# A change to a kernel

A Trainium2 kernel in raw Bass. Each change is traced through the code before it is run; then its result is given, and at the end why.

## The kernel

This version passes the check below. Parts that the changes do not touch are left out, as marked.

~~~python
import numpy as np
import concourse.bass as bass
from concourse import mybir
from contextlib import ExitStack
F32 = mybir.dt.float32
F32R = mybir.dt.float32r
BF16 = mybir.dt.bfloat16
F16 = mybir.dt.float16
I32 = mybir.dt.int32
U32 = mybir.dt.uint32
U8 = mybir.dt.uint8
ALU = mybir.AluOpType
ACT = mybir.ActivationFunctionType
AX = mybir.AxisListType
P = 128
N = 4096
D = 512
H = 8
DK = D // H
# ... lines 20 to 22 left out
CD = D // P
CF = F // P
QT = 64
T = N // QT
HP = H // 2
VW = 2 * DK + 1
KVW = D + HP * VW
G = 512
NG = N // G
TG = G // P
TQ = G // QT
BYTES = QT // 8
WORDS = BYTES // 4
KVX = KVW + T * WORDS
RF = 256
NF = N // RF
TF = RF // P
CK = 2
KEYS = CK * P
MASKED = -8e9
RESET = 1e30
BANK = 512
HB = BANK // KEYS
U = HP // HB
NB = 6
ROUNDS = (T * (N // KEYS) + NB - 1) // NB
IMAX = (ROUNDS + 2) * NB
B = N // P
CELL = B
# ... lines 52 to 55 left out
W = SPAN // P
WIDE = W + CELL
BLOCKS = (ROUNDS * NB + NB + ITEMS - 1) // ITEMS
FILL = -(-(BLOCKS * SPAN + WIDE) // (2 * P)) * 2
DUMP = FILL * P
REC_K, REC_NONE, REC = 0, CK, 2 * CK
def wait_alone(engine, passed, *waits):
# ... lines 63 to 69 stand in the diff
        ps = lambda name, shape: ctx.enter_context(nc.psum_tensor(f"qkv_{name}", shape, F32))
        with ExitStack() as loaded:
            raw = lambda name, cols: loaded.enter_context(nc.sbuf_tensor(f"qkv_{name}", [P, CD, cols], F32))
# ... lines 73 to 78 left out
        bq = sb("bq", [P, CD])
        bk = sb("bk", [QT, D])
        bk_parts = sb("bk_parts", [QT, D], F32R)
# ... lines 82 to 102 stand in the diff
        gf = sb("gf", [P, T])
        cum = sb("cum", [P, T])
        place = sb("place", [P, TQ])
        filled = sb("filled", [P, TQ])
        index = sb("index", [P, T], I32)
        end = sb("end", [T, 1])
# ... lines 109 to 111 left out
        room = adj[:, :, :, :].rearrange("p n b q -> p (n b q)").bitcast(F32)
        part = lambda n, cols: room[:, n * WIDE:n * WIDE + cols]
        cells = room[:, 0:2 * WIDE].rearrange("p (w k) -> p w k", k=2)
        low = [part(2 + n, WIDE) for n in range(2)]
# ... lines 116 to 126 stand in the diff
        w_in = [sem(f"w_in_{n}") for n in "qkv"]
        b_in, c_in = sem("b_in"), sem("c_in")
        early_in, zero_set = sem("early_in"), sem("zero_set")
        x_in = [sem(f"x_in_{b}") for b in range(2)]
# ... lines 131 to 137 stand in the diff
        w_high_done, w_low_done = sem("w_high_done"), sem("w_low_done")
        x_first = [sem(f"x_first_{b}") for b in range(2)]
        x_high_done, x_low_done = sem("x_high_done"), sem("x_low_done")
        adj_in = [sem(f"adj_in_{b}") for b in range(ADJ)]
        own_in = sem("own_in")
        own_done, flag_done = sem("own_done"), sem("flag_done")
        pairs_done, fours_done, bits_done = (sem(f"{name}_done") for name in ("pairs", "fours", "bits"))
        bits_out = sem("bits_out")
        cnt_done = sem("cnt_done")
        base_done = sem("base_done")
        placed = sem("placed")
# ... lines 149 to 155 stand in the diff
        passed = sem("passed")
        block = ctx.enter_context(nc.Block())
# ... lines 158 to 167 stand in the diff
                sp.dma_start(w[n][:, :, :], a[name].rearrange("(c p) o -> p c o", p=P)).then_inc(w_in[n], 16)
            for t in range(T):
                if t >= ADJ:
                    wait_alone(sp, passed, (flag_done, t - ADJ + 1))
                sp.dma_start(adj[:, t % ADJ, :, :], a["adj_tab"][t * N:(t + 1) * N, :].rearrange("(p b) q -> p b q", b=B))\
                    .then_inc(adj_in[t % ADJ], 16)
                if t == ADJ - 1:
                    sp.wait_ge(zeroed, 1)
                    for n in range(4):
                        sp.dma_start(cell_tab[n * (DUMP // 4):(n + 1) * (DUMP // 4), :].rearrange("(p f) a -> p (f a)", p=P),
# ... lines 178 to 184 stand in the diff
            with sp.Fori(0, count) as k:
                wait_alone(sp, passed, (cells_free, k + 1))
                sp.dma_start(cells[:, 0:W, :], cell_tab[bass.ds(k * SPAN, SPAN), :].rearrange("(p f) a -> p f a", p=P))\
# ... lines 188 to 191 left out
                wait_alone(sp, passed, (rec_done, k + 1))
                sp.dma_start(rec_tab[bass.ds(k * (SPAN // CK), SPAN // CK), :].rearrange("(p f) r -> p (f r)", p=P),
                             rec[:, :, :].rearrange("p f r -> p (f r)")).then_inc(rec_out, 16)
            for b in range(2):
                sp.wait_ge(q_out[b], 16 * NG // 2)
                sp.wait_ge(kv_out[b], 16 * NG // 2)
            sp.wait_ge(bits_out, 16)
        @block.gpsimd
        def _(pool):
            pool.dma_start(own_half[:, :, :], a["own_half"].rearrange("p (t h) -> p t h", h=2)).then_inc(own_in, 16)
            pool.dma_start(bq[:, :], a["bq"]).then_inc(b_in, 16)
            for row in (0, 32):
                pool.dma_start(bk[row:row + 1, :], a["bk"].rearrange("(a o) -> a o", a=1)).then_inc(b_in, 16)
            pool.memset(q[0][:, :, :, :], 0.0).then_inc(zeroed, 1)
            for b in range(2):
                for c in range(HP):
                    at = D + c * VW + DK
                    pool.memset(kv[b][:, :, at:at + 1], 1.0).then_inc(zeroed, 1)
            pool.wait_ge(zeros_out, 16 * 4)
            def scatter(n):
                wait_alone(pool, passed, (placed, n + 1))
                for t in range(n * TQ, (n + 1) * TQ):
                    pool.indirect_dma_start(out=cell_tab, out_offset=bass.IndirectOffsetOnAxis(ap=index[:, t:t + 1].bitcast(U32), axis=0),
                                            in_=word[:, t, :], in_offset=None).then_inc(scattered, 16)
            def load(g):
                wait_alone(pool, passed, (kv_sum, (g - 1) * 2 * TG))
                pool.dma_start(x[g % 2][:, :, :], a["xT"][:, g * G:(g + 1) * G].rearrange("(c p) n -> p c n", p=P))\
                    .then_inc(x_in[g % 2], 16)
            def split(g):
                b = g % 2
                wait_alone(pool, passed, (x_high_done, g + 1))
                pool.tensor_tensor(x_low[b][:, :, :], x[b][:, :, :], x_high[b][:, :, :].bitcast(F32), ALU.subtract)\
# ... lines 224 to 252 stand in the diff
            PASSES = ((0, 0), (1, 0), (0, 1))
            weight_part = lambda n, k: (w_high[n][:, :, :], w_low[n][:, :, :])[k]
            row_part = lambda b, k: (x_high[b][:, :, :], x_low[b][:, :, :])[k]
            TERMS = [(i, l, k) for i in range(CD) for l, k in PASSES]
            def sums(n):
                pe.wait_ge(cnt_done, n + 1)
                tiles = slice(n * TQ, (n + 1) * TQ)
                at = n * 2 * TQ
# ... lines 261 to 271 stand in the diff
                if n in PAST:
                    items(PAST[n])
            def group(g):
                b = g % 2
                pe.wait_ge(x_low_done, g + 1)
                for c in range(CD):
# ... lines 278 to 280 left out
                    if g or c >= 2:
                        pe.wait_ge(q_done, g * CD + c - 1)
                    for i, l, k in TERMS:
                        mm = pe.matmul(q_ps[:, c % 2, :], weight_part(0, k)[:, i, c * P:(c + 1) * P], row_part(b, l)[:, i, :],
                                       start=(i, l, k) == TERMS[0], stop=(i, l, k) == TERMS[-1])
                    mm.then_inc(q_sum, 1)
                for t in range(TG):
                    for n in range(2):
# ... lines 289 to 296 left out
                        for i, l, k in TERMS:
                            mm = pe.matmul(kv_ps[:, at % 4, :], row_part(b, l)[:, i, t * P:(t + 1) * P], weight_part(1 + n, k)[:, i, :],
                                           start=(i, l, k) == TERMS[0], stop=n == 1 and (i, l, k) == TERMS[-1])
                        if n == 0:
                            mm = pe.matmul(kv_ps[:, at % 4, :], pick[:, :], bk_parts[:, :], start=False, stop=True)
                        mm.then_inc(kv_sum, 1)
# ... lines 303 to 305 left out
        def _(act):
# ... lines 307 to 313 left out
            def split(g):
# ... lines 315 to 318 left out
                act.activation(x_high[g % 2][:, :, :], x[g % 2][:, :, :], ACT.Copy).then_inc(x_high_done, 1)
            split(0)
            for n in range(3):
                act.wait_ge(w_in[n], 16)
                act.activation(w_high[n][:, :, :], w[n][:, :, :], ACT.Copy).then_inc(w_high_done, 1)
            split(1)
            act.wait_ge(bias_done, 1)
            act.wait_ge(b_in, 16 * 3)
            for row in (0, 32):
# ... lines 328 to 349 stand in the diff
                act.wait_ge(q_done, (g + 1) * CD)
                act.dma_start(q_tab[g * TQ * P:(g + 1) * TQ * P, :].rearrange("(t p) f -> p t f", p=P),
                              q[b][:, :, :, :].rearrange("p t c q -> p t (c q)")).then_inc(q_out[b], 16)
                if g and g + 1 < NG:
                    split(g + 1)
                if g >= 2:
# ... lines 356 to 367 stand in the diff
                    act.activation(both[:, :, 0:DK], heads[:, :, 0, :], ACT.Copy)
                    act.activation(both[:, :, DK + 1:VW], heads[:, :, 1, :], ACT.Copy).then_inc(kv_done, 1)
                act.wait_ge(kv_done, (g + 1) * 2 * TG)
# ... lines 371 to 378 stand in the diff
            at = 0
            def link(ins):
                nonlocal at
                at = at + 1
# ... lines 383 to 388 stand in the diff
            dve.tensor_copy(pick[32:33, :], ones[32:33, :]).then_inc(bias_done, 1)
            def split(g):
# ... lines 391 to 398 left out
            def add_own(t):
                dve.wait_ge(adj_in[t % ADJ], t // ADJ * 16 + 16)
                rows = adj[:, t % ADJ, :, :].rearrange("p b q -> p (b q)")
                for h in range(2):
# ... lines 403 to 424 stand in the diff
                link(dve.tensor_tensor(red[:, :, :], found[:, :, :], weight[:, :].unsqueeze(1).broadcast_to([P, TQ, B]), ALU.mult))
                link(dve.tensor_reduce(word[:, tiles, 0], red[:, :, 0:LOW], AX.X, ALU.add))
                link(dve.tensor_reduce(word[:, tiles, 1], red[:, :, LOW:B], AX.X, ALU.add))
                link(dve.tensor_tensor(word[:, tiles, 1], word[:, tiles, 1], cell[:, tiles], ALU.add))
            def starts(n):
                tiles = slice(n * TQ, (n + 1) * TQ)
# ... lines 431 to 443 left out
                dve.sem_inc(placed, 1)
# ... lines 445 to 451 left out
            dve.tensor_tensor(bk_parts[32:33, :], bk[32:33, :], bk_parts[32:33, :].bitcast(F32), ALU.subtract).then_inc(bias_done, 1)
            split(1)
            dve.wait_ge(c_in, 16 * len(CONSTS))
            for n in range(NG):
                for i in range(TQ):
# ... lines 457 to 461 left out
                    if n and i == TQ - 2:
                        starts(n - 1)
                marks(n)
# ... lines 465 to 472 stand in the diff
            link(dve.tensor_copy(rounds[:, 0:1], need[:, 0:1]))
            link(dve.tensor_scalar(rounds[:, 1:2], need[:, 0:1], -1.0, None, op0=ALU.add))
            link(dve.tensor_scalar(need[:, 1:2], need[:, 0:1], float(NB), float(NB), op0=ALU.mult, op1=ALU.add))
            link(dve.tensor_scalar(blk[:, :], iota_item[:, 0:IMAX:ITEMS], need[:, 1:2], None, op0=ALU.is_lt))
            link(dve.tensor_reduce(need[:, 1:2], blk[:, :], AX.X, ALU.add))
# ... lines 478 to 484 stand in the diff
                nonlocal at
                at = k * LINKS + links_from
# ... lines 487 to 496 left out
                lo, turn = 0, 0
                for step in (1, 2, 4, 8, 16):
# ... lines 499 to 505 left out
                    lo, turn = lo + step, 1 - turn
# ... lines 507 to 554 left out
                dve.sem_inc(rec_done, 1)
                dve.wait_ge(rec_out, k * 16 + 16)
                dve.sem_inc(cells_free, 1)
            with dve.Fori(0, count) as k:
                decode(k)
def attend(nc, kv, spread, q_tab, kv_tab, rec_tab, it_tile, it_reset, rounds, ctx_out, ident_in, which_in):
    with ExitStack() as ctx:
        sb = lambda name, shape, dt=F32: ctx.enter_context(nc.sbuf_tensor(f"att_{name}", shape, dt))
        ring = lambda name, n, shape, dt=F32: [sb(f"{name}_{b}", shape, dt) for b in range(n)]
        ps = lambda name, shape: ctx.enter_context(nc.psum_tensor(f"att_{name}", shape, F32))
        sem = lambda name: ctx.enter_context(nc.semaphore(f"att_{name}"))
        sems = lambda name, n: [sem(f"{name}_{b}") for b in range(n)]
        ident = sb("ident", [P, P])
        ident_b = sb("ident_b", [P, P], BF16)
        which = sb("which", [P, QT], I32)
# ... lines 570 to 575 stand in the diff
        s = ring("s", R2, [P, HP, KEYS])
        pT = sb("pT", [P, U, HB * CK, P])
        gmax = ring("gmax", NB, [P, HP])
# ... lines 579 to 582 left out
        orun = ring("orun", R3, [P, HP, DK + 1])
# ... lines 584 to 586 left out
        o_ps = ps("o_ps", [P, BANK])
        values_of = lambda m: o_ps[:, m * (DK + 1):(m + 1) * (DK + 1)]
# ... lines 589 to 595 stand in the diff
        max_done = sem("max_done")
        stat_done = sem("stat_done")
# ... lines 598 to 604 left out
        passed = sem("passed")
        block = ctx.enter_context(nc.Block())
        class Item:
            def __init__(self, k, b):
                self.k, self.b = k + b // NB, b % NB
                self.i = self.k * NB + self.b
                self.uses = self.k * 16 + 16
            def ahead(self, n):
                return Item(self.k, self.b + n)
            def reused(self, n):
                return not (isinstance(self.i, int) and self.i < n)
            def use(self, n):
                return self.k * (NB // n) + (self.b // n + 1)
        def each_step(engine, step, count):
            for b in range(NB):
                step(Item(0, b))
# ... lines 621 to 633 stand in the diff
                               (maskT_done, (it.i - NB + 1) * CK),
                               (kv_in[it.b], it.k * (16 * CK)))
                sp.dma_start(rec[it.b][:, :], rec_tab[bass.ds(it.i * P, P), :]).then_inc(rec_in[it.b], 16)
# ... lines 637 to 648 stand in the diff
                    store(Item(it.k - 1 if it.b == 0 else it.k, NB - 1 if it.b == 0 else it.b - 1))
                load_rec(it.ahead(REC_AHEAD))
# ... lines 651 to 653 left out
            for b in range(NB):
                load_rec(Item(0, b))
                if b == 1:
                    sp.dma_start(ident[:, :], ident_in).then_inc(const_in, 16)
                    sp.dma_start(which[:, :], which_in).then_inc(const_in, 16)
                if b < Q_AHEAD:
                    load_q(Item(0, b))
            for b in range(NB, REC_AHEAD):
                load_rec(Item(0, b))
# ... lines 663 to 669 stand in the diff
            for b in range(R3):
                wait_alone(sp, passed, (q_in[b], count * (NB // R3 * 16) + (16 * len(range(b, Q_AHEAD, R3)))))
        @block.gpsimd
        def _(pool):
            count = pool.value_load(rounds[0:1, 0:1], min_val=2, max_val=ROUNDS)
# ... lines 675 to 677 left out
            def load_kv(it):
                wait_alone(pool, passed, (rec_in[it.b], it.uses))
                if it.reused(NB):
                    wait_alone(pool, passed, (pv_done, (it.i - NB + 1) * U))
# ... lines 682 to 691 stand in the diff
        @block.tensor
        def _(pe):
            pe.wait_ge(const_in, 32)
            pe.wait_ge(init, 3)
            count = pe.value_load(rounds[0:1, 0:1], min_val=2, max_val=ROUNDS)
            def keysT(it, u):
                if u == 0:
                    pe.wait_ge(kv_in[it.b], it.uses * CK)
                if u or it.reused(1):
                    pe.wait_ge(tr_read, it.i * U + u)
                for n in range(HB * CK):
                    at, c = (u * HB + n // CK) * P, n % CK
                    mm = pe.transpose(tr_ps[:, n * P:(n + 1) * P], kv[it.b][:, c, at:at + P], ident[:, :])
                mm.then_inc(tr_done, 1)
            def scores(it):
                r = it.b % R2
                pe.wait_ge(maskT_done, (it.i + 1) * CK)
                pe.wait_ge(q_in[it.b % R3], it.use(R3) * 16)
# ... lines 710 to 717 left out
                for u in range(HB):
                    for j, n in ((0, 0), (1, 1), (0, 1), (1, 0)):
                        of, to, c = slice(j * DK, (j + 1) * DK), slice(n * QT, (n + 1) * QT), 2 * u + n
# ... lines 721 to 723 left out
                mm.then_inc(s_done, 1)
# ... lines 725 to 759 left out
        def _(act):
# ... lines 761 to 768 left out
            def probs(it):
# ... lines 770 to 772 left out
                act.activation(alpha[it.b][:, :], mdiff[it.b][:, :], ACT.Exp, scale=SCALE).then_inc(alpha_done, 1)
# ... lines 774 to 781 left out
            def probT(it, j):
# ... lines 783 to 785 left out
                act.activation(pT[:, j, :, :].rearrange("p c q -> p (c q)"), pT_ps[:, j, :], ACT.Copy).then_inc(pT_read, 1)
            def step(it):
# ... lines 788 to 798 left out
        def _(dve):
            dve.memset(mrun[NB - 1][:, :], 0.0).then_inc(init, 1)
            dve.memset(orun[R3 - 1][:, :, :], 0.0).then_inc(init, 1)
            dve.wait_ge(init, 2)
            dve.wait_ge(const_in, 32)
            dve.tensor_scalar(ident_b[:, :], ident[:, :], MASKED, None, op0=ALU.mult).then_inc(init, 1)
            count = dve.value_load(rounds[0:1, 0:1], min_val=2, max_val=ROUNDS)
            STAT, MASK, FADE = 3, CK, 1
            PER = STAT + MASK + FADE
            AHEAD = 3 * MASK + 2 * STAT
            def link(ins, at):
# ... lines 810 to 826 stand in the diff
                    dve.tensor_scalar(maskT[it.b % R2][:, c, :, :], hits[:, c, :].unsqueeze(1).broadcast_to([P, 2, QT]),
                                      0.0, rec[it.b][:, REC_NONE + c:REC_NONE + c + 1].bitcast(F32),
                                      op0=ALU.is_equal, op1=ALU.max).then_inc(maskT_done, 1)
            def stats(it, at):
                old, new = mrun[(it.b - 1) % NB][:, :], mrun[it.b][:, :]
                reset = it_reset[:, bass.ds(it.i, 1)]
                wait_alone(dve, passed, (s_done, it.i + 1))
# ... lines 834 to 839 left out
                dve.scalar_tensor_tensor(mdiff[it.b][:, :], old, reset, new, op0=ALU.add, op1=ALU.subtract).then_inc(chain, 1)
                link(dve.tensor_scalar(negm[it.b][:, :], new, -SCALE, None, op0=ALU.mult), at + 3)
                dve.sem_inc(stat_done, 1)
            def fade(it, at):
                old, new = orun[(it.b - 1) % R3], orun[it.b % R3]
                if it.reused(1):
# ... lines 846 to 852 stand in the diff
                new = orun[it.b % R3][:, :, :].rearrange("p m v -> p (m v)")
                dve.tensor_tensor(new, new, o_ps[:, 0:HP * (DK + 1)], ALU.add).then_inc(o_done, 1)
            def step(it):
# ... lines 856 to 860 left out
            for b in range(2):
                masks(Item(0, b), b * (MASK + STAT))
# ... lines 863 to 869 stand in the diff
        ps = lambda name, shape: ctx.enter_context(nc.psum_tensor(f"ff_{name}", shape, F32))
        ident = sb("ident", [P, P])
        high = [sb(f"high_{n}", [P, CD * D if n == 0 else CD * F], F32R) for n in range(3)]
        b1 = sb("b1", [P, CF])
        bv = sb("bv", [P, CD])
        BO, G1, BE1, B2, G2, BE2 = range(6)
        cx = sb("cx", [P, TF, 2, HP, DK + 1])
# ... lines 877 to 880 left out
        RING, LAG = 3, 2
# ... lines 882 to 888 left out
        zero = sb("zero", [P, 1])
# ... lines 890 to 893 left out
        c_in, cx_in, x_in, stored = sem("c_in"), sem("cx_in"), sem("x_in"), sem("stored")
# ... lines 895 to 909 left out
        passed = sem("passed")
        block = ctx.enter_context(nc.Block())
        first = lambda g: isinstance(g, int) and g == 0
# ... lines 913 to 930 left out
        def _(sp):
            rows = lambda ap, g: ap[bass.ds(g * RF, RF), :].rearrange("(t p) f -> p t f", p=P)
# ... lines 933 to 942 stand in the diff
                sp.dma_start(xr[:, :, :], rows(x_rows, g)).then_inc(x_in, 16)
            def store(g, b):
                wait_alone(sp, passed, (ob_done, (g + 1) * TF))
                sp.dma_start(rows(out, g), h1[b][:, :, :]).then_inc(stored, 16)
            load_cx(0)
            load_x(0)
            sp.dma_start(ident[:, :], ident_in).then_inc(c_in, 16)
            sp.dma_start(bv[:, :], b_v).then_inc(c_in, 16)
            sp.dma_start(b1[:, :], b_1).then_inc(c_in, 16)
            def step(g, b):
# ... lines 953 to 962 left out
        def _(pe):
            pe.wait_ge(c_in, 16 * 3)
            def transposes(g, kind, src):
                for n in range(TB):
# ... lines 967 to 974 left out
                    mm.then_inc(tr_done, 1)
# ... lines 976 to 1155 left out
                def link(ins):
                    nonlocal at
                    at = at + 1
                    ins.then_inc(chain, 1)
                    dve.wait_ge(chain, at)
# ... lines 1161 to 1212 left out
def layer(nc, a):
    dram = lambda name, shape, dt=F32: nc.dram_tensor(name, shape, dt, kind="Internal").ap()
    q_tab = dram("q_tab", [T * P, HP * QT])
# ... lines 1216 to 1226 stand in the diff
            vec = ahead.enter_context(nc.sbuf_tensor("vec", [P, 6, D], F32))
            w = [ahead.enter_context(nc.sbuf_tensor(f"w_{name}", [P, cols], F32)) for name, _, cols in sizes]
            kv = [ahead.enter_context(nc.sbuf_tensor(f"kv_{b}", [P, CK, KVX], F32)) for b in range(NB)]
        early = [(raw[:, :].rearrange("p (c o) -> p c o", c=c), a[name].rearrange("(c p) o -> p c o", p=P))
                 for raw, (name, c, _) in zip(w, sizes)]
        dst, src = early.pop()
# ... lines 1233 to 1239 stand in the diff
            for name, _, cols in sizes:
# ... lines 1241 to 1251 stand in the diff
    own = p[:, None] * B // QT == t[None, :]
    i = np.arange(8)
    bit = (i // 4 + i // 2 % 2 * 2 + i % 2 * 4)[:, None, None] + 8 * np.arange(4)[None, None, :]
    which = np.broadcast_to(np.uint32(1) << bit.astype(np.uint32), (8, WORDS, 4)).astype(np.uint32)
    return {
        "ident": np.eye(P, dtype=np.float32),
        "which": np.tile(which.reshape(-1).view(np.int32), (P, 1)),
        "iota_item": np.tile(np.arange(IMAX, dtype=np.float32), (P, 1)),
# ... lines 1260 to 1288 left out
~~~

## The check

Each version is built for the chip and then run in the instruction-level simulator with its race detector on. The run must end, and the outputs must be finite and agree with the reference within bounds. A version can fail by a data race, a semaphore race, a deadlock, NaN or inf, wrong values, a read of memory that it has not written, or a refusal by the build. The simulator fills memory that was never written with NaN and refuses most reads of bytes that still belong to an earlier tile.

## Change 1, to the kernel above

~~~diff
--- before.py
+++ after.py
@@ -63,7 +63,7 @@
     for semaphore, value in waits:
         engine.wait_ge(semaphore, value)
         engine.sem_inc(passed, 1)
-def project_and_list(nc, a, q_tab, kv_tab, cell_tab, rec_tab, it_tile, it_reset, rounds, early, zero):
+def project_and_list(nc, a, q_tab, kv_tab, cell_tab, rec_tab, it_tile, it_reset, it_last, rounds, early, zero):
     with ExitStack() as ctx:
         sb = lambda name, shape, dt=F32: ctx.enter_context(nc.sbuf_tensor(f"qkv_{name}", shape, dt))
         sem = lambda name: ctx.enter_context(nc.semaphore(f"qkv_{name}"))
@@ -82,21 +82,24 @@
         pick = sb("pick", [QT, P], F32R)
         q = [sb(f"q_{b}", [P, TQ, HP, QT]) for b in range(2)]
         kv = [sb(f"kv_{b}", [P, TG, KVW]) for b in range(2)]
-        flag = [sb(f"flag_{b}", [P, B, QT], BF16) for b in range(2)]
+        flag = [sb(f"flag_{b}", [P, B, QT], U8) for b in range(2)]
+        either = sb("either", [P, TQ, B], I32)
+        red = sb("red", [P, TQ, B])
+        found = sb("found", [P, TQ, B])
         ADJ = 4
         adj = sb("adj", [P, ADJ, B, QT], I32)
-        bits = sb("bits", [P, B, T, BYTES], U8)
+        bits = sb("bits", [P, B, T, WORDS], I32)
         own = sb("own", [P, T])
         own_half = sb("own_half", [P, T, 2])
         below = sb("below", [P, P])
         ident = sb("ident", [P, P])
         dump = sb("dump", [P, T])
+        zeros = sb("zeros", [P, 1])
         weight = sb("weight", [P, B])
         cell = sb("cell", [P, T])
         iota_item = sb("iota_item", [P, IMAX])
         ones = sb("ones", [P, P])
-        red = sb("red", [P, TQ, B])
-        found = sb("found", [P, TQ, B])
+        minus = sb("minus", [T, P])
         word = sb("word", [P, T, 2])
         cnt = sb("cnt", [P, T])
         gi = sb("gi", [P, T], I32)
@@ -116,11 +119,10 @@
         top = [part(4 + n, WIDE) for n in range(2)]
         since = [part(6 + n, WIDE) for n in range(2)]
         z = [part(8 + n, W) for n in range(8)]
-        past = room[0:T, 8 * WIDE:8 * WIDE + IMAX]
-        diag = room[0:T, 8 * WIDE + IMAX:8 * WIDE + IMAX + T]
-        rnd = room[:, 8 * WIDE + IMAX + T:8 * WIDE + IMAX + T + IMAX // NB]
+        past = room[0:T - 1, 8 * WIDE:8 * WIDE + 1 + IMAX]
+        diag = room[0:T, 9 * WIDE + IMAX:9 * WIDE + IMAX + T]
+        rnd = room[:, 9 * WIDE + IMAX + T:9 * WIDE + IMAX + T + IMAX // NB]
         rec = room[:, 16 * WIDE:16 * WIDE + REC * W // CK].bitcast(I32).rearrange("p (w r) -> p w r", r=REC)
-        it_f = it_tile[:, :].bitcast(F32)
         q_ps = ps("q_ps", [P, 2, G])
         kv_ps = ps("kv_ps", [P, 4, D])
         l_ps = ps("l_ps", [P, 2, BANK])
@@ -131,7 +133,7 @@
         q_out = [sem(f"q_out_{b}") for b in range(2)]
         kv_out = [sem(f"kv_out_{b}") for b in range(2)]
         zeroed = sem("zeroed")
-        zeros_out = sem("zeros_out")
+        zeros_out, zeros_set = sem("zeros_out"), sem("zeros_set")
         q_sum, q_done = sem("q_sum"), sem("q_done")
         kv_sum, kv_done = sem("kv_sum"), sem("kv_done")
         bias_done = sem("bias_done")
@@ -149,7 +151,6 @@
         scattered = sem("scattered")
         past_done, tile_sum, tile_read = sem("past_done"), sem("tile_sum"), sem("tile_read")
         counted = sem("counted")
-        it_done = sem("it_done")
         cells_free, cells_in = sem("cells_free"), sem("cells_in")
         rec_done, rec_out = sem("rec_done"), sem("rec_out")
         chain = sem("chain")
@@ -158,10 +159,9 @@
         CONSTS = ("own", "below", "ident", "dump", "weight", "cell", "iota_item")
         TILES = [(n, min(n + BANK, IMAX)) for n in range(0, IMAX, BANK)]
         CHUNKS = 3 * CD
-        SUMS = {10 * (n + 1) + (4 if n + 1 < NG else 2): n for n in range(NG)}
-        PAST = {85: 0, 86: 1, 89: 2}
-        PAST_READ = {88: 0, 90: 1, 92: 2}
-        FLAGS = [[t for t in range(T) if max(0, -(-(4 * t - 17) // 3)) == n] for n in range(NG * CHUNKS)]
+        SUMS = {10 * (n + 1) + (4 if n + 1 < NG else -1): n for n in range(NG)}
+        PAST = {82: 0, 83: 1, 85: 2, 86: 3, 88: 4, 89: 5}
+        PAST_READ = {83: 0, 84: 1, 86: 2, 87: 3, 89: 4, 90: 5}
         @block.sync
         def _(sp):
             for n, name in enumerate(("wqT", "wkT", "wvT")):
@@ -178,7 +178,7 @@
                                      q[0][:, :, :, :].rearrange("p t c q -> p (t c q)")[:, 0:FILL // 2]).then_inc(zeros_out, 16)
             sp.wait_ge(bits_done, T)
             sp.dma_start(kv_tab[:, KVW:KVX].bitcast(I32).rearrange("(p b) f -> p b f", b=B),
-                         bits[:, :, :, :].rearrange("p b t n -> p b (t n)").bitcast(I32)).then_inc(bits_out, 16)
+                         bits[:, :, :, :].rearrange("p b t n -> p b (t n)")).then_inc(bits_out, 16)
             sp.wait_ge(counted, 1)
             sp.wait_ge(scattered, 16 * T)
             count = sp.value_load(blocks[0:1, 0:1], min_val=1, max_val=BLOCKS)
@@ -224,29 +224,14 @@
                     .then_inc(x_low_done, 1)
             for g in range(2, NG):
                 load(g)
+                if g == NG - 1:
+                    scatter(g - 1)
                 split(g)
                 if g < NG - 1:
                     scatter(g - 2)
                 if g == NG - 2:
                     scatter(g - 1)
-            for n in range(NG - 2, NG):
-                scatter(n)
-            pool.wait_ge(tile_read, len(TILES))
-            pool.tensor_scalar(it_f, it_f, float(T - 1), None, op0=ALU.min).then_inc(it_done, 1)
-            pool.memset(it_reset[:, 0:1], 0.0).then_inc(it_done, 1)
-            pool.wait_ge(it_done, 2)
-            pool.tensor_tensor(it_reset[:, 1:IMAX], it_f[:, 1:IMAX], it_f[:, 0:IMAX - 1], ALU.subtract).then_inc(it_done, 1)
-            pool.wait_ge(it_done, 3)
-            pool.tensor_scalar(it_reset[:, :], it_reset[:, :], -RESET, None, op0=ALU.mult).then_inc(it_done, 1)
-            pool.tensor_scalar(it_tile[:, :], it_f, float(WORDS), None, op0=ALU.mult).then_inc(it_done, 1)
-            for b in range(2):
-                pool.wait_ge(q_out[b], 16 * NG // 2)
-                pool.wait_ge(kv_out[b], 16 * NG // 2)
-            pool.wait_ge(bits_done, T)
-            for buffer in zero:
-                pool.memset(buffer, 0.0).then_inc(zero_set, 1)
-            pool.wait_ge(zero_set, len(zero))
-            pool.wait_ge(it_done, 5)
+            scatter(NG - 1)
             pool.wait_ge(scattered, 16 * T)
         @block.tensor
         def _(pe):
@@ -261,11 +246,15 @@
                 pe.matmul(l_ps[:, 0, at:at + TQ], below[:, :], cnt[:, tiles], start=True, stop=True)
                 pe.matmul(l_ps[:, 0, at + TQ:at + 2 * TQ], ones[:, :], cnt[:, tiles], start=True, stop=True).then_inc(base_done, 1)
             def items(n):
-                lo, hi = TILES[n]
+                (lo, hi), step = TILES[n // 2], n % 2
                 pe.wait_ge(past_done, 1)
-                if n == 2:
-                    pe.wait_ge(tile_read, 1)
-                pe.matmul(l_ps[:, 1 - n % 2, 0:hi - lo], ones[0:T, :], past[:, lo:hi], start=True, stop=True).then_inc(tile_sum, 1)
+                if n >= 2:
+                    pe.wait_ge(tile_read, n - 1)
+                out = l_ps[:, 1 - step, 0:hi - lo]
+                mm = pe.matmul(out, ones[0:T - 1, :], past[:, 1 + lo:1 + hi], start=True, stop=not step)
+                if step:
+                    mm = pe.matmul(out, minus[0:T - 1, :], past[:, lo:hi], start=False, stop=True)
+                mm.then_inc(tile_sum, 1)
             def chunk(n):
                 if n in SUMS:
                     sums(SUMS[n])
@@ -328,22 +317,20 @@
                 act.activation(bk_parts[row:row + 1, :], bk[row:row + 1, :], ACT.Copy).then_inc(bias_done, 1)
             act.wait_ge(zeroed, 1 + 2 * HP)
             act.wait_ge(zeros_out, 16 * 4)
-            def flags(n):
-                for t in FLAGS[n]:
-                    act.wait_ge(own_done, 2 * t + 2)
-                    if t >= 2:
-                        act.wait_ge(bits_done, t - 1)
-                    act.activation(flag[t % 2][:, :, :], adj[:, t % ADJ, :, :].bitcast(U32), ACT.Sign).then_inc(flag_done, 1)
             def items(n):
-                lo, hi = TILES[n]
+                (lo, hi), step = TILES[n // 2], n % 2
+                to, scale = ((it_tile, float(WORDS)), (it_reset, -RESET))[step]
                 act.wait_ge(tile_sum, n + 1)
-                act.activation(it_f[:, lo:hi], l_ps[:, 1 - n % 2, 0:hi - lo], ACT.Copy).then_inc(tile_read, 1)
+                act.activation(to[:, lo:hi], l_ps[:, 1 - step, 0:hi - lo], ACT.Copy, scale=scale).then_inc(tile_read, 1)
+            def evicted(n):
+                if n in PAST_READ:
+                    items(PAST_READ[n])
             def group(g):
                 b = g % 2
                 if g >= 2:
                     act.wait_ge(q_out[b], g // 2 * 16)
                 for c in range(CD):
-                    flags(g * CHUNKS + c)
+                    evicted(g * CHUNKS + c)
                     act.wait_ge(q_sum, g * CD + c + 1)
                     act.activation(q[b][:, :, c, :], q_ps[:, c % 2, :].rearrange("p (t q) -> p t q", q=QT),
                                    ACT.Identity, bias=bq[:, c:c + 1]).then_inc(q_done, 1)
@@ -356,12 +343,10 @@
                     act.wait_ge(kv_out[b], g // 2 * 16)
                 for t in range(TG):
                     at = g * 2 * TG + 2 * t
-                    flags(g * CHUNKS + CD + 2 * t)
-                    if g * CHUNKS + CD + 2 * t in PAST_READ:
-                        items(PAST_READ[g * CHUNKS + CD + 2 * t])
+                    evicted(g * CHUNKS + CD + 2 * t)
                     act.wait_ge(kv_sum, at + 1)
                     act.activation(kv[b][:, t, 0:D], kv_ps[:, at % 4, :], ACT.Copy).then_inc(kv_done, 1)
-                    flags(g * CHUNKS + CD + 2 * t + 1)
+                    evicted(g * CHUNKS + CD + 2 * t + 1)
                     act.wait_ge(kv_sum, at + 2)
                     both = kv[b][:, t, D:KVW].rearrange("p (c v) -> p c v", v=VW)
                     heads = kv_ps[:, (at + 1) % 4, :].rearrange("p (c j d) -> p c j d", j=2, d=DK)
@@ -371,8 +356,16 @@
                 act.dma_start(kv_tab[g * G:(g + 1) * G, 0:KVW].rearrange("(t p) f -> p t f", p=P), kv[b][:, :, :]).then_inc(kv_out[b], 16)
             for g in range(NG):
                 group(g)
+            for b in range(2):
+                act.wait_ge(q_out[b], 16 * NG // 2)
+                act.wait_ge(kv_out[b], 16 * NG // 2)
             for dst, src in early:
                 act.dma_start(dst, src).then_inc(early_in, 16)
+            act.wait_ge(counted, 1)
+            act.wait_ge(zeros_set, 1)
+            for buffer in zero:
+                act.activation(buffer, zeros[:, :].unsqueeze(2).broadcast_to([P, CK, KVX]), ACT.Copy).then_inc(zero_set, 1)
+            act.wait_ge(zero_set, len(zero))
             act.wait_ge(early_in, 16 * len(early))
         @block.vector
         def _(dve):
@@ -383,6 +376,9 @@
                 ins.then_inc(chain, 1)
                 dve.wait_ge(chain, at)
             link(dve.memset(ones[:, :], 1.0))
+            link(dve.memset(minus[:, :], -1.0))
+            link(dve.memset(zeros[:, :], 0.0))
+            dve.sem_inc(zeros_set, 1)
             link(dve.memset(pick[:, :].bitcast(F32), 0.0))
             link(dve.memset(bk_parts[:, :].bitcast(F32), 0.0))
             link(dve.tensor_copy(pick[0:1, :], ones[0:1, :]))
@@ -403,22 +399,21 @@
                     diagonal = rows[:, h * B:h * B + (B - 1) * (QT + 1) + 1:QT + 1]
                     dve.tensor_scalar(diagonal, diagonal, own_half[:, t, h:h + 1], None, op0=ALU.add).then_inc(own_done, 1)
             def pack(t):
-                x = flag[t % 2]
-                pairs, fours = x[:, :, 0:QT // 2], x[:, :, 0:QT // 4]
+                x = flag[t % 2][:, :, :].bitcast(I32)
+                dve.wait_ge(own_done, 2 * t + 2)
+                dve.tensor_scalar(flag[t % 2][:, :, :], adj[:, t % ADJ, :, :], 0.0, None, op0=ALU.not_equal).then_inc(flag_done, 1)
                 dve.wait_ge(flag_done, t + 1)
-                dve.scalar_tensor_tensor(pairs, x[:, :, QT // 2:QT], 2.0, x[:, :, 0:QT // 2], op0=ALU.mult, op1=ALU.add)\
-                   .then_inc(pairs_done, 1)
-                dve.wait_ge(pairs_done, t + 1)
-                dve.scalar_tensor_tensor(fours, pairs[:, :, QT // 4:QT // 2], 4.0, pairs[:, :, 0:QT // 4], op0=ALU.mult, op1=ALU.add)\
-                   .then_inc(fours_done, 1)
-                dve.wait_ge(fours_done, t + 1)
-                dve.scalar_tensor_tensor(bits[:, :, t, :], fours[:, :, BYTES:2 * BYTES], 16.0, fours[:, :, 0:BYTES], op0=ALU.mult, op1=ALU.add)\
-                   .then_inc(bits_done, 1)
+                out = bits[:, :, t, :]
+                for half, shift, done, to in ((4 * WORDS, 1, pairs_done, x), (2 * WORDS, 2, fours_done, x), (WORDS, 4, bits_done, out)):
+                    dve.scalar_tensor_tensor(to[:, :, 0:half], x[:, :, half:2 * half], shift, x[:, :, 0:half],
+                                             op0=ALU.logical_shift_left, op1=ALU.bitwise_or).then_inc(done, 1)
+                    dve.wait_ge(done, t + 1)
             def marks(n):
                 tiles = slice(n * TQ, (n + 1) * TQ)
                 dve.wait_ge(bits_done, (n + 1) * TQ)
-                link(dve.tensor_reduce(red[:, :, :], bits[:, :, tiles, :].rearrange("p b t n -> p t b n"), AX.X, ALU.max))
-                link(dve.scalar_tensor_tensor(found[:, :, :], red[:, :, :], 0.0, own[:, tiles].unsqueeze(2).broadcast_to([P, TQ, B]),
+                first, second = (bits[:, :, tiles, n].rearrange("p b t -> p t b") for n in range(WORDS))
+                link(dve.tensor_tensor(either[:, :, :], first, second, ALU.bitwise_or))
+                link(dve.scalar_tensor_tensor(found[:, :, :], either[:, :, :], 0.0, own[:, tiles].unsqueeze(2).broadcast_to([P, TQ, B]),
                                               op0=ALU.not_equal, op1=ALU.max))
                 link(dve.tensor_reduce(cnt[:, tiles], found[:, :, :], AX.X, ALU.add))
                 dve.sem_inc(cnt_done, 1)
@@ -465,8 +460,10 @@
             starts(NG - 1)
             link(dve.tensor_tensor(diag[:, :], cum[0:T, :], ident[0:T, 0:T], ALU.mult))
             link(dve.tensor_reduce(end[:, :], diag[:, :], AX.X, ALU.add))
-            link(dve.tensor_scalar(past[:, :], iota_item[0:T, :], end[:, 0:1], None, op0=ALU.is_ge))
+            link(dve.memset(past[:, 0:1], 0.0))
+            link(dve.tensor_scalar(past[:, 1:1 + IMAX], iota_item[0:T - 1, :], end[0:T - 1, 0:1], None, op0=ALU.is_ge))
             dve.sem_inc(past_done, 1)
+            link(dve.tensor_scalar(it_last[:, :], cum[:, :], -1.0, float(P), op0=ALU.add, op1=ALU.mult))
             last = cum[:, T - 1:T]
             link(dve.tensor_scalar(rnd[:, :], iota_item[:, 0:IMAX:NB], last, None, op0=ALU.is_lt))
             link(dve.tensor_reduce(need[:, 0:1], rnd[:, :], AX.X, ALU.add))
@@ -478,7 +475,7 @@
             link(dve.tensor_copy(blocks[:, :], need[:, 1:2]))
             dve.sem_inc(counted, 1)
             dve.sem_inc(cells_free, 1)
-            dve.wait_ge(tile_sum, len(TILES))
+            dve.wait_ge(tile_sum, 2 * len(TILES))
             count = dve.value_load(blocks[0:1, 0:1], min_val=1, max_val=BLOCKS)
             links_from, LINKS = at, 83
             def decode(k):
@@ -570,6 +567,7 @@
         R2, R3 = 2, 3
         rec = ring("rec", NB, [P, REC], I32)
         qT = ring("qT", R3, [P, HP, QT])
+        words = ring("words", R3, [P, CK, WORDS], I32)
         hits = sb("hits", [P, CK, QT], I32)
         maskT = ring("maskT", R2, [P, CK, 2, QT], BF16)
         kT = ring("kT", R2, [P, HP, KEYS])
@@ -589,7 +587,8 @@
         const_in, spread_in = sem("const_in"), sem("spread_in")
         rec_in, kv_in = sems("rec_in", NB), sems("kv_in", NB)
         q_in = sems("q_in", R3)
-        ctx_stored = sem("ctx_stored")
+        words_done = sem("words_done")
+        ctx_stored = sems("ctx_stored", R3)
         maskT_done = sem("maskT_done")
         tr_done, tr_read = sem("tr_done"), sem("tr_read")
         s_done = sem("s_done")
@@ -621,13 +620,10 @@
             with engine.Fori(1, count) as k:
                 for b in range(NB):
                     step(Item(k, b))
-        REC_AHEAD, KV_AHEAD, Q_AHEAD = NB + 2, NB - 1, R3
+        REC_AHEAD, KV_AHEAD, WORDS_AHEAD, Q_AHEAD = NB + 2, NB - 1, 4, R3
         @block.sync
         def _(sp):
             count = sp.value_load(rounds[0:1, 0:1], min_val=2, max_val=ROUNDS)
-            def rows(tab, it):
-                first = sp.value_load(it_tile[0:1, bass.ds(it.i, 1)], min_val=0, max_val=(T - 1) * WORDS)
-                return tab[bass.ds(first * (P // WORDS), P), :]
             def load_rec(it):
                 if it.reused(NB):
                     wait_alone(sp, passed,
@@ -637,12 +633,13 @@
             def load_q(it):
                 if it.reused(R3):
                     wait_alone(sp, passed, (s_done, it.i - R3 + 1))
-                sp.dma_start(qT[it.b % R3][:, :, :].rearrange("p c q -> p (c q)"), rows(q_tab, it)).then_inc(q_in[it.b % R3], 16)
+                tile = sp.value_load(it_tile[0:1, bass.ds(it.i, 1)], min_val=0, max_val=(T - 1) * WORDS)
+                sp.dma_start(qT[it.b % R3][:, :, :].rearrange("p c q -> p (c q)"), q_tab[bass.ds(tile * (P // WORDS), P), :])\
+                    .then_inc(q_in[it.b % R3], 16)
             def store(it):
-                if it.reused(1):
-                    wait_alone(sp, passed, (ctx_stored, it.i * 16))
                 wait_alone(sp, passed, (o_done, it.i + 1))
-                sp.dma_start(rows(ctx_out, it), orun[it.b % R3][:, :, :].rearrange("p h d -> p (h d)")).then_inc(ctx_stored, 16)
+                sp.dma_start(ctx_out[bass.ds(it.i * P, P), :], orun[it.b % R3][:, :, :].rearrange("p h d -> p (h d)"))\
+                    .then_inc(ctx_stored[it.b % R3], 16)
             def step(it):
                 load_q(it.ahead(Q_AHEAD))
                 if it.reused(1):
@@ -663,7 +660,8 @@
             each_step(sp, step, count)
             last = sp.value_load(rounds[0:1, 1:2], min_val=1, max_val=ROUNDS - 1)
             store(Item(last, NB - 1))
-            wait_alone(sp, passed, (ctx_stored, count * (16 * NB)))
+            for b in range(R3):
+                wait_alone(sp, passed, (ctx_stored[b], count * (NB // R3 * 16)))
             sp.wait_ge(spread_in, 16 * len(spread))
             for b in range(NB):
                 wait_alone(sp, passed, (rec_in[b], count * 16 + 16 * len(range(b, REC_AHEAD, NB))))
@@ -682,10 +680,19 @@
                 for c in range(CK):
                     gather(kv[it.b][:, c, :].bitcast(I32), kv_tab.bitcast(I32), rec[it.b][:, REC_K + c:REC_K + c + 1],
                            bounds_check=N - 1, oob_is_err=False).then_inc(kv_in[it.b], 16)
+            def take_words(it):
+                tile = pool.value_load(it_tile[0:1, bass.ds(it.i, 1)], min_val=0, max_val=(T - 1) * WORDS)
+                wait_alone(pool, passed, (kv_in[it.b], it.uses * CK))
+                if it.reused(R3):
+                    wait_alone(pool, passed, (maskT_done, (it.i - R3 + 1) * CK))
+                pool.tensor_copy(words[it.b % R3][:, :, :], kv[it.b][:, :, bass.ds(KVW + tile, WORDS)].bitcast(I32)).then_inc(words_done, 1)
             def step(it):
                 load_kv(it.ahead(KV_AHEAD))
+                take_words(it.ahead(WORDS_AHEAD))
             for b in range(KV_AHEAD):
                 load_kv(Item(0, b))
+            for b in range(WORDS_AHEAD):
+                take_words(Item(0, b))
             each_step(pool, step, count)
             for b in range(NB):
                 wait_alone(pool, passed, (kv_in[b], count * (16 * CK) + 16 * CK * len(range(b, KV_AHEAD, NB))))
@@ -810,17 +817,15 @@
                 ins.then_inc(chain, 1)
                 dve.wait_ge(chain, at)
             def masks(it, at):
-                dve.wait_ge(rec_in[it.b], it.uses)
-                dve.wait_ge(kv_in[it.b], it.uses * CK)
+                dve.wait_ge(words_done, it.i + 1)
                 if it.reused(1):
                     dve.wait_ge(maskT_done, it.i * CK)
-                tile = dve.value_load(it_tile[0:1, bass.ds(it.i, 1)], min_val=0, max_val=(T - 1) * WORDS)
                 for c in range(CK):
-                    words = kv[it.b][:, c, bass.ds(KVW + tile, WORDS)].bitcast(I32)
                     dve.tensor_tensor(hits[:, c, :].rearrange("p (i w n) -> p i w n", w=WORDS, n=4),
-                                      words.unsqueeze(1).unsqueeze(3).broadcast_to([P, 8, WORDS, 4]),
+                                      words[it.b % R3][:, c, :].unsqueeze(1).unsqueeze(3).broadcast_to([P, 8, WORDS, 4]),
                                       which[:, :].rearrange("p (i w n) -> p i w n", w=WORDS, n=4), ALU.bitwise_and).then_inc(chain, 1)
                 dve.wait_ge(chain, at + CK)
+                dve.wait_ge(rec_in[it.b], it.uses)
                 if it.reused(R2):
                     dve.wait_ge(s_done, it.i - R2 + 1)
                 for c in range(CK):
@@ -846,7 +851,7 @@
                     dve.wait_ge(o_done, it.i)
                 dve.wait_ge(alpha_done, it.i + 1)
                 if it.reused(R3):
-                    dve.wait_ge(ctx_stored, (it.i - R3 + 1) * 16)
+                    dve.wait_ge(ctx_stored[it.b % R3], (it.use(R3) - 1) * 16)
                 link(dve.tensor_tensor(new[:, :, :], old[:, :, :], alpha[it.b][:, :].unsqueeze(2).broadcast_to([P, HP, DK + 1]), ALU.mult), at + 1)
             def merge(it):
                 dve.wait_ge(pv_done, (it.i + 1) * U)
@@ -863,7 +868,7 @@
                 stats(Item(0, b), b * (MASK + STAT) + MASK)
             masks(Item(0, 2), 2 * (MASK + STAT))
             each_step(dve, step, count)
-def feed_forward(nc, x_rows, ctx_rows, weights, rest, vec, raw, xr, b_v, b_1, ident_in, out):
+def feed_forward(nc, x_rows, ctx_items, it_last, weights, rest, vec, raw, xr, b_v, b_1, ident_in, out):
     with ExitStack() as ctx:
         sb = lambda name, shape, dt=F32: ctx.enter_context(nc.sbuf_tensor(f"ff_{name}", shape, dt))
         sem = lambda name: ctx.enter_context(nc.semaphore(f"ff_{name}"))
@@ -933,10 +938,11 @@
             def load_cx(g):
                 if not first(g):
                     wait_alone(sp, passed, (cn_done, g))
-                tiles = ctx_rows[bass.ds(g * (2 * RF), 2 * RF), :].rearrange("(t n j q) f -> n q t j f", n=2, j=2, q=QT)
-                for n in range(2):
-                    for t in range(TF):
-                        sp.dma_start(cx[n * QT:(n + 1) * QT, t, :, :, :].rearrange("q j c v -> q j (c v)"), tiles[n, :, t, :, :]).then_inc(cx_in, 16)
+                for t in range(TF):
+                    for n in range(2):
+                        row = sp.value_load(it_last[0:1, bass.ds(g * (2 * TF) + (2 * t + n), 1)], min_val=0, max_val=(IMAX - 1) * P)
+                        sp.dma_start(cx[n * QT:(n + 1) * QT, t, :, :, :].rearrange("q j c v -> q j (c v)"),
+                                     ctx_items[bass.ds(row, P), :].rearrange("(j q) f -> q j f", q=QT)).then_inc(cx_in, 16)
             def load_x(g):
                 if not first(g):
                     wait_alone(sp, passed, (h1_done, g * TF))
@@ -1216,11 +1222,12 @@
     kv_tab = dram("kv_tab", [N, KVX])
     cell_tab = dram("cell_tab", [DUMP + T * P, 2])
     rec_tab = dram("rec_tab", [BLOCKS * SPAN // CK, REC], I32)
-    ctx_rows = dram("ctx_rows", [T * P, HP * (DK + 1)])
+    ctx_items = dram("ctx_items", [IMAX * P, HP * (DK + 1)])
     with ExitStack() as ctx:
         sb = lambda name, shape, dt: ctx.enter_context(nc.sbuf_tensor(name, shape, dt))
         it_tile = sb("it_tile", [P, IMAX], I32)
         it_reset = sb("it_reset", [P, IMAX], F32)
+        it_last = sb("it_last", [P, T], I32)
         rounds = sb("rounds", [P, 2], I32)
         sizes = (("woT", CD, CD * D), ("w1T", CD, CD * F), ("w2T", CF, CF * D))
         with ExitStack() as ahead:
@@ -1233,7 +1240,7 @@
         spread = [(dst[:, c:c + CD, :], src[:, c:c + CD, :]) for c in range(0, CF, CD)]
         early += [(vec[:, n, :], a[name].rearrange("(a o) -> a o", a=1).broadcast_to([P, D]))
                   for n, name in enumerate(("bo", "g1", "be1", "b2", "g2", "be2"))]
-        project_and_list(nc, a, q_tab, kv_tab, cell_tab, rec_tab, it_tile, it_reset, rounds, early, [b[:, :, :] for b in kv])
+        project_and_list(nc, a, q_tab, kv_tab, cell_tab, rec_tab, it_tile, it_reset, it_last, rounds, early, [b[:, :, :] for b in kv])
         sb("vec_place", [P, 6, D], F32)
         with ExitStack() as kept:
             place = lambda name, cols: kept.enter_context(nc.sbuf_tensor(name, [P, cols], F32))
@@ -1241,11 +1248,11 @@
                 place(f"place_{name}", cols)
             for b in range(NB):
                 place(f"place_kv_{b}", CK * KVX)
-            attend(nc, kv, spread, q_tab, kv_tab, rec_tab, it_tile, it_reset, rounds, ctx_rows, a["ident"], a["which"])
+            attend(nc, kv, spread, q_tab, kv_tab, rec_tab, it_tile, it_reset, rounds, ctx_items, a["ident"], a["which"])
         rest = [sb(f"rest_{name}", [P, cols], F32R) for name, _, cols in sizes]
         raw = [it_tile[:, b * BANK:(b + 1) * BANK].bitcast(F32) for b in range(2)]
         xr = it_reset[:, 0:TF * D].rearrange("p (t d) -> p t d", d=D)
-        feed_forward(nc, a["x"], ctx_rows, w, rest, vec, raw, xr, a["bv"], a["b1"], a["ident"], a["out"])
+        feed_forward(nc, a["x"], ctx_items, it_last, w, rest, vec, raw, xr, a["bv"], a["b1"], a["ident"], a["out"])
 def constants():
     p = np.arange(P)
     t = np.arange(T)
~~~

### Trace

1. Hunks in order.
- Signature gains `it_last`. `flag` becomes U8, `either` is new, `red`/`found` move before `adj`, `bits` becomes I32 words; `zeros` and `minus` are new.
- `past` has T-1 rows and 1+IMAX columns; `diag`/`rnd` shift.
- Semaphores: `zeros_set` added, `it_done` removed. SUMS, PAST and PAST_READ are retimed.
- Pool loses the item arithmetic and the zeroing; scatter order changes.
- PE `items` has six steps on `l_ps`; ACT evicts them to `it_tile`/`it_reset` and writes `zero`.
- DVE `pack`, `marks` and past/`it_last` change.
- Attend: `words` ring on Pool, `ctx_stored` split in three, contexts stored per item in `ctx_items`.
- `load_cx` picks rows through `it_last`.

2. Packing. QT=64 bytes bitcast to I32 give 16 words per b. Halves 8, 4, 2 join q with q+32 (shift 1), q+16 (shift 2), q+8 (shift 4), the old bit layout. Each byte stays at or below 255, so nothing crosses bytes. Every step is followed by `dve.wait_ge(done, t + 1)`, so the reuse of `flag[t % 2]` is ordered. `own_done` 2t+2 was already needed through ACT, so `add_own(t)` precedes `pack(t)`. SP still frees adj by `flag_done`. Closed.

3. Marks. WORDS=2, so `first, second` cover both words; OR into `either`, not_equal 0, max with own. A nonzero int32 stays nonzero in fp32. Closed.

4. Item table. IMAX=1038, TILES has 3 entries, so n is 0..5. `past[k, 1+i]` = (i >= end[k]) for k 0..62; its column sum is the tile of i and never exceeds 63, replacing the min. The odd step adds `minus` times the column before: the difference, scaled by -RESET. Column 0 is memset to 0, so item 0 gives 0. The group is start, then start=False/stop=True in one bank, with no other group in that bank between. Closed.

5. Schedule of that table. PE items at chunks 82, 83, 85, 86, 88, 89 wait tile_read -, -, 1, 2, 3, 4. ACT reads at 83, 84, 86, 87, 89, 90, each before evicting its chunk. At chunk 86 PE needs read 2, done by ACT at 84; at 88 read 3, done at 86; at 89 read 4, done at 87. No cycle. Does step 1 write bank 0 while DVE reads sums there? `past_done` follows `starts(NG - 1)`. sums(7) at 79 needs cnt_done 8; `starts(6)` before it needs base_done 7 from chunk 74. Closed.

6. Pool order. g=6 does scatter 4 and 5, g=7 does scatter 6 before split(7), then scatter 7: all eight once. scatter(6) needs placed 7, which needs chunk 74 in PE group 6, fed by split(6). No deadlock.

7. Zeroing. The `zero` buffers were allocated in `ahead`, which overlaps project buffers. From a common base, vec plus w is 86016 bytes for F=2048 (F is not printed) and six kv buffers of 9248 end at 141504. The omitted lines 73-78 prevent an exact map. If the low parts share the raw buffers, as `load(g)` waiting for `kv_sum` suggests, q and kv end near 135824, flag at 139920, either at 140944, red at 141968, found at 142992, then adj. The zone would then stop inside red. ACT waits q_out, kv_out and `counted`, which follows the last linked use of flag, either and red. Adj, used by decode, lies beyond. No fault is shown.

8. `room`. past is at 8*WIDE, diag at 9*WIDE+IMAX: disjoint. Decode may overwrite past only after `dve.wait_ge(tile_sum, 2 * len(TILES))`, 6 increments from PE. `links_from` is read after the new links. Closed.

9. Words ring. Pool prologue loads kv 0..4 and takes words 0..3; words 3 waits maskT_done 2, item 0. At step i, item i+4 waits masks through i+1. Can the next gather overwrite kv before the copy ends? `load_kv` waits pv_done of the old item, which needs its masks, which need words_done. DVE reads words before maskT_done. The last item is count*6+3, waiting (count*6+1)*CK, and DVE masks reach count*6+2. Closed. The copy is I32 to I32; whether Pool moves raw bits above 2^24 the Trainium skill does not say, a small doubt.

10. ctx_stored. Item i uses slot i%3; fade waits (use-1)*16: item 3 waits 16, item 6 (k=1, b=0, use 3) waits 32. The final wait is count*2*16. Rows i*P are distinct. Closed.

11. it_last = (cum-1)*128, so it names the final item of each tile, within (IMAX-1)*P. DVE writes it before the first block ends; feed_forward reads it after, and its memory is not reused. Index 4g+2t+n matches the old (t n) order. Four DMAs per g still raise cx_in, as before.

12. Shapes of that DMA. Destination: `cx[n * QT:(n + 1) * QT, t, :, :, :].rearrange("q j c v -> q j (c v)")` is [64, 2, 260]. The removed source was `-> n q t j f`, indexed to q j f, also [64, 2, 260]. The new source is `ctx_items[bass.ds(row, P), :].rearrange("(j q) f -> j q f", q=QT)`, which is [2, 64, 260]. Does anything reorder it? No further rearrange follows. The axes j and q are swapped against the destination.

13. Consequence. Other copies in the file flatten one side so that shapes are equal: `qT[...].rearrange("p c q -> p (c q)")` against a two-dimensional table, `rec[...]` as `p (f r)`, `bits` as `p b (t n)`. If the builder compares operand shapes, [64, 2, 260] against [2, 64, 260] would be refused. If only element counts (33280 on both sides) were compared, destination (q, j) in flat order would receive flat source row 2q+j: q=1, j=0 gets row 2, meaning source j=0, q=2. Contexts would go to wrong queries and heads, giving finite wrong values.

14. Weighing. The swap in `load_cx` is certain on every schedule. A refusal comes at build time, before any run; wrong values are the alternative if shapes are not compared. The zone map and the Pool copy remain lesser doubts. The forecast is a build refusal over the mismatched DMA shapes.

Verdict before the run: the build refuses it (chance of passing: 12 in 100).

### Result

The version passed the check. It also gave the right result on a Trainium2 chip.

## Why change 1 passed

A near version failed with a data race:

~~~text
RaceCondition: Single-core race (core 0)
WRITE(kv_5) without proper synchronization with prior op READ(qkv_adj) which is DVE instruction #547, but this WRITE is only synchronized with DVE instructions through #537.
Prior Instruction I-3380 : DVE TensorScalarPtr wait:S[qkv_cells_in]>=R[DVE_tmp_3377] out=[dt.float32@qkv_adj_set+2496:[[8192, 128], [1, 416]]] in=[dt.float32@qkv_adj_set+1:[[8192, 128], [2, 416]], 0, dt.float32@qkv_iota_item_set+1:[[1038, 128], [1, 416]]] op0=AluOpType.is_gt reverse0=False op1=AluOpType.mult reverse1=False apply_transpose=False is_tensor_scalar_addr=False is_scalar_tensor_tensor=True is_tensor_tensor_scan=False negate_second_output=False  update:S[qkv_chain]++1
[cut]
~~~

From that version to this one:

~~~diff
--- before.py
+++ after.py
@@ -84,4 +84,7 @@
         kv = [sb(f"kv_{b}", [P, TG, KVW]) for b in range(2)]
         flag = [sb(f"flag_{b}", [P, B, QT], U8) for b in range(2)]
+        either = sb("either", [P, TQ, B], I32)
+        red = sb("red", [P, TQ, B])
+        found = sb("found", [P, TQ, B])
         ADJ = 4
         adj = sb("adj", [P, ADJ, B, QT], I32)
@@ -98,7 +101,4 @@
         ones = sb("ones", [P, P])
         minus = sb("minus", [T, P])
-        either = sb("either", [P, TQ, B], I32)
-        red = sb("red", [P, TQ, B])
-        found = sb("found", [P, TQ, B])
         word = sb("word", [P, T, 2])
         cnt = sb("cnt", [P, T])
@@ -362,5 +362,5 @@
             for dst, src in early:
                 act.dma_start(dst, src).then_inc(early_in, 16)
-            act.wait_ge(bits_done, T)
+            act.wait_ge(counted, 1)
             act.wait_ge(zeros_set, 1)
             for buffer in zero:
~~~

The place most likely to break is the clearing of the six attention buffers, `act.activation(buffer, zeros[:, :]...)`, while project buffers are still live beneath them. `decode` works in `room`, a view of `adj`, and runs after `counted`, so no ACT wait printed before the clearing can cover it. Address separation has to. The change puts `either`, `red` and `found`, 1024 bytes each per partition, in front of `adj`.

With the trace's likely map (F taken as 2048), the cleared zone ends at 141504. `adj` starts near 142992 here, but near 139920 in the near version, roughly 1,570 bytes inside the zone. The message shows that overlap: WRITE(kv_5) against a DVE READ(qkv_adj) that waits on `qkv_cells_in`, a decode instruction, with synchronization only through #537.

The zone now ends inside `red`, which `marks` still uses after the last `bits_done`. `act.wait_ge(counted, 1)` follows those linked uses; `act.wait_ge(bits_done, T)` did not. Placement removes the reported race. The placement alone, or the wait alone, is not run. The rule, that a write over bytes that another engine's earlier instruction reads must be synchronized with that read, comes from the message, as does the overlap of `kv_5` with `adj` in the near version; the exact offsets are inferred from the printed allocations, with F taken as 2048 and some lines left out. `load_cx` also holds: both its sides have shape [64, 2, 260].

The trace in hindsight. Steps 12 and 13 went wrong. They quote the source as ending in `-> j q f`, but the printed line is `ctx_items[bass.ds(row, P), :].rearrange("(j q) f -> q j f", q=QT)`. That is [64, 2, 260], equal to the destination, and partition q receives rows j*64+q. Neither the refusal nor the swapped contexts exists in the passing version. Rereading the line against the quotation would have shown this before any run. Step 14 then called the invented swap certain on every schedule.

Step 7 had the real risk and nearly closed it: its figures 141504 and 142992 leave 1488 bytes between the zone and `adj`, and it named `counted` as following the last use of `red`. It also said that `adj`, used by decode, lies beyond the zone, which is the deciding fact. It did not say that `adj` has to lie there because decode outlives `counted`, and step 14 ranked the map as a lesser doubt.

To carry over. When buffers of a later phase are cleared while an earlier phase still runs, add up where the cleared zone ends, and check that each buffer under it has its last use before the awaited semaphore and that buffers used later lie beyond it. Before calling a DMA's axes swapped, compare the quoted rearrange with the printed one character by character.
